# A change to a kernel

A Trainium2 kernel in raw Bass. Each change is traced through the code before it is run; then its result is given, and at the end why.

## The inputs

From the reference program:

~~~python
kernel_name = 'mk_gnn_ffn_d2_gnn_r8_e9f0b8'
~~~

The reference program's inputs, by name, type and shape:

~~~text
x: float32 [6250, 256]
src: int32 [100000]
dst: int32 [100000]
edge_weight: float32 [100000]
L0_gnn_W1: float32 [256, 256]
L0_gnn_al1: float32 [2, 128]
L0_gnn_ar1: float32 [2, 128]
L0_gnn_b1: float32 [2, 128]
L0_gnn_W2: float32 [256, 256]
L0_gnn_al2: float32 [1, 256]
L0_gnn_ar2: float32 [1, 256]
L0_gnn_b2: float32 [1, 256]
L0_ffn_Wg: float32 [256, 8]
L0_ffn_bg: float32 [8]
L0_ffn_W1: float32 [8, 256, 512]
L0_ffn_b1: float32 [8, 512]
L0_ffn_W2: float32 [8, 512, 256]
L0_ffn_b2: float32 [8, 256]
L1_gnn_W1: float32 [256, 256]
L1_gnn_b1: float32 [256]
L1_gnn_W2: float32 [256, 256]
L1_gnn_b2: float32 [256]
L1_gnn_gamma: float32 [256]
L1_gnn_beta: float32 [256]
L1_ffn_Wr: float32 [256, 8]
L1_ffn_br: float32 [8]
L1_ffn_W1: float32 [8, 256, 512]
L1_ffn_b1: float32 [8, 512]
L1_ffn_W2: float32 [8, 512, 256]
L1_ffn_b2: float32 [8, 256]
L1_ffn_gamma: float32 [256]
L1_ffn_beta: float32 [256]
~~~

## The kernel

This version passes the check below. Parts that the changes do not touch are left out, as marked.

~~~python
import concourse.bass as bass
from concourse import mybir
from contextlib import ExitStack
F32 = mybir.dt.float32
BF16 = mybir.dt.bfloat16
I32 = mybir.dt.int32
I16 = mybir.dt.int16
ALU = mybir.AluOpType
ACT = mybir.ActivationFunctionType
AX = mybir.AxisListType
N, D, E = 6250, 256, 100000
HALVES = D // 128
TILE, GROUP_TILES, WIN = 128, 8, 80
GE = TILE * GROUP_TILES
GROUPS = -(-E // GE)
EP = GROUPS * GE
TILES = EP // TILE
# ... lines 18 to 50 left out
    def sb(self, name, shape, dt=F32):
        return self.ctx.enter_context(self.nc.sbuf_tensor(f"{self.name}_{name}", shape, dt))
# ... lines 53 to 64 left out
def plan_steps(nc, io, keep, dram):
    with Phase(nc, "plan") as ph:
# ... lines 67 to 76 left out
        ones = ph.sb("ones", [128, GROUPS])
# ... lines 78 to 101 left out
        def _(sp):
            sp.dma_start(first[:, :], io["first_dst"].to_broadcast([128, GROUPS])).then_inc(loaded, 16)
            sp.dma_start(last[:, :], io["last_dst"].to_broadcast([128, GROUPS])).then_inc(loaded, 16)
# ... lines 105 to 116 left out
            sp.dma_start(keep["n0B"][:, :], dram["n0f"].to_broadcast([128, STEP_TAB])).then_inc(tabs, 16)
# ... lines 118 to 128 left out
            pool.iota(winx[:, :], pattern=[[1, WIN]], base=0, channel_multiplier=0)
            pool.drain().then_inc(iotas, 1)
        @block.vector
        def _(dve):
            dve.wait_ge(iotas, 1)
            dve.tensor_copy(gidx[:, :], gidxi[:, :])
            dve.tensor_copy(step[:, :], stepi[:, :])
            dve.tensor_copy(lanef[:, :], lane[:, :])
            dve.tensor_copy(keep["winx"][:, :], winx[:, :])
            dve.memset(ones[:, :], 1.0)
            dve.wait_ge(loaded, 80)
            assert WIN == 80 and NP // 16 < 1024
            dve.tensor_copy(firstf[:, :], first[:, :])
            dve.tensor_tensor(span[:, :], last[:, :], first[:, :], ALU.subtract)
            dve.drain()
            dve.tensor_scalar(last[:, :], span[:, :], 4, None, ALU.arith_shift_right)
            dve.drain()
            dve.tensor_scalar(span[:, :], last[:, :], 205.0, None, ALU.mult)
            dve.drain()
            dve.tensor_scalar(last[:, :], span[:, :], 10, None, ALU.arith_shift_right)
            dve.drain()
            dve.tensor_scalar(windows[:, :], last[:, :], 1.0, None, ALU.add)
            dve.drain()
            dve.tensor_tensor_scan(ends[:, :], ones[:, :], windows[:, :], 0.0, ALU.mult, ALU.add)
            dve.drain()
            dve.tensor_tensor(starts[:, :], ends[:, :], windows[:, :], ALU.subtract)
            dve.drain()
            for c in range(2):
                dve.tensor_scalar(pick[:, :], starts[:, :], step[:, c:c + 1], None, ALU.is_le, ALU.add,
                                  accum_out=g1[:, c:c + 1])
                dve.drain()
                dve.tensor_scalar(g1[:, c:c + 1], g1[:, c:c + 1], 1.0, None, ALU.subtract)
                dve.drain()
                dve.scalar_tensor_tensor(pick[:, :], gidx[:, :], g1[:, c:c + 1], firstf[:, :], ALU.is_equal,
                                         ALU.mult, accum_out=fg[:, c:c + 1])
                dve.drain()
                dve.scalar_tensor_tensor(pick[:, :], gidx[:, :], g1[:, c:c + 1], starts[:, :], ALU.is_equal,
                                         ALU.mult, accum_out=sg[:, c:c + 1])
                dve.drain()
            dve.tensor_tensor(sg[:, :], step[:, :], sg[:, :], ALU.subtract)
            dve.drain()
            dve.scalar_tensor_tensor(n0[:, :], sg[:, :], float(WIN), fg[:, :], ALU.mult, ALU.add)
            dve.drain()
            dve.tensor_scalar(n0[:, :], n0[:, :], float(NP), None, ALU.min)
            dve.drain()
            dve.tensor_copy(n0i[:, :], n0[:, :])
            dve.tensor_copy(gi[:, :], g1[:, :])
            dve.tensor_scalar(nit[:, :], ends[0:1, GROUPS - 1:GROUPS], float(GROUPS) + 0.5,
                              float(LONG_LOOPS - LOOPS), ALU.is_gt, ALU.mult)
            dve.drain()
            dve.tensor_scalar(niti[:, :], nit[:, :], float(LOOPS), None, ALU.add)
            dve.drain()
            dve.tensor_copy(keep["n0tab"][:, STEP_TAB:STEP_TAB + 1], niti[:, :])
            dve.drain().then_inc(made, 1)
            dve.tensor_tensor(reset[:, :], dst[:, :], prev[:, :], ALU.not_equal)
            dve.tensor_copy(dst16[:, :], dst[:, 0:GE])
            dve.drain()
            dve.tensor_scalar(reset[:, :], reset[:, :], -BIG, None, ALU.mult)
            dve.drain().then_inc(made, 1)
            dve.tensor_copy(keep["dst"][:, :], dsti[:, :])
            dve.wait_ge(cols_in, 32)
            dve.tensor_scalar(keep["ew"][:, :], keep["ew"][:, :], 0.0, None, ALU.max)
            dve.wait_ge(tabs, 48)
            dve.tensor_scalar(keep["nodeB"][:, :], keep["n0B"][:, :], lanef[:, 0:1], None, ALU.add)
            dve.drain()
def edge_walk(nc, keep, dram, name, table, heads):
    H, gat = max(heads, 1), heads > 0
    RW = D + heads
    acc, sums = keep["acc"], keep["sums"]
    with Phase(nc, name) as ph:
        Z = [ph.sb(f"rows{k}", [128, GROUP_TILES, RW]) for k in range(UNROLL)]
        idx = [ph.sb(f"idx{k}", [128, GROUP_TILES], I32) for k in range(UNROLL)]
        dloc = ph.sb("dloc", [128, GROUP_TILES])
        S0 = [ph.sb(f"hot{k}", [128, GROUP_TILES, WIN]) for k in range(2)]
        S = [[ph.sb(f"whot{k}_{h}", [128, GROUP_TILES, WIN]) for h in range(H)] for k in range(2)]
        if gat:
            dstB = [ph.sb(f"dstB{k}", [WIN, GE], I16) for k in range(2)]
            erw = [ph.sb(f"erw{k}", [WIN, 3 * H], BF16) for k in range(2)]
            R = [ph.sb(f"reset{k}", [H, GE + 1]) for k in range(2)]
            S0T = [ph.sb(f"hotT{k}", [WIN, GE], BF16) for k in range(2)]
# ... lines 209 to 219 stand in the diff
            fx = ph.sb("fx", [H, H])
            fs = ph.sb("fs", [H, 1])
            ones = ph.sb("ones", [H, 128])
            onesb = ph.sb("onesb", [1, 128], BF16)
            psE = ph.ps("el_rows", [H, GE])
            psC = [ph.ps(f"cols{k}", [128, 512]) for k in range(2)]
            ident = keep["ident"]
        else:
            ones = ph.sb("ones", [128, 1])
# ... lines 229 to 237 stand in the diff
        def turns(eng):
            return eng.value_load(keep["n0tab"][0:1, STEP_TAB:STEP_TAB + 1], min_val=LOOPS, max_val=LONG_LOOPS)
        def walk(eng, a, b, c):
            n = turns(eng)
            if a:
                a(0, 0)
            for stage, s in ((a, 1), (b, 0)):
                if stage:
                    stage(s, s)
            with eng.Fori(0, n) as i:
                for j in range(UNROLL):
                    for stage, lag in ((b, 1), (a, 2), (c, 0)):
                        if stage:
                            stage(i * UNROLL + (j + lag), (j + lag) % UNROLL)
            if b:
                b(n * UNROLL + 1, 1)
            for s in (0, 1):
                if c:
                    c(n * UNROLL + s, s)
        if gat:
            @block.sync
            def _(sp):
                def load(s, k):
                    g = sp.value_load(keep["gtab"][0:1, bass.ds(s, 1)], min_val=0, max_val=GROUPS - 1)
                    n0 = sp.value_load(keep["n0tab"][0:1, bass.ds(s, 1)], min_val=0, max_val=NP)
                    sp.wait_ge(cols2, s + 1)
                    sp.sem_inc(sp_tick, 1)
                    sp.dma_start(dstB[k % 2][:, :], dram["dst16"][bass.ds(g, 1), :].to_broadcast([WIN, GE])) \
                      .then_inc(inputs[k % 2], 16)
                    sp.dma_start(R[k % 2][:, :], dram["reset"][bass.ds(g, 1), :].to_broadcast([H, GE + 1])) \
                      .then_inc(inputs[k % 2], 16)
                    sp.dma_start(erw[k % 2][:, :], dram[f"er{heads}"][bass.ds(n0, WIN), :]) \
                      .then_inc(inputs[k % 2], 16)
                walk(sp, load, None, None)
        @block.gpsimd
        def _(pool):
            def gather(s, k):
                pool.wait_ge(rows_used6, s + 1)
                pool.wait_ge(idx_ready, s + 1)
                pool.sem_inc(pool_tick, 1)
                for t in range(GROUP_TILES):
                    pool.indirect_dma_start(
                        out=Z[k][:, t, :], out_offset=None, in_=table,
                        in_offset=bass.IndirectOffsetOnAxis(ap=idx[k][:, t:t + 1], axis=0),
                        bounds_check=N - 1, oob_is_err=False).then_inc(gathered[k], 16)
            walk(pool, gather, None, None)
        @block.scalar
        def _(act):
            def copy_idx(s, k):
                g = act.value_load(keep["gtab"][0:1, bass.ds(s, 1)], min_val=0, max_val=GROUPS - 1)
                act.activation(idx[k % UNROLL][:, :], keep["src"][:, bass.ds(g * GROUP_TILES, GROUP_TILES)],
                               ACT.Copy).then_inc(idx_ready, 1)
            def a(s, k):
# ... lines 291 to 300 stand in the diff
                act.wait_ge(rows_used6, s + (UNROLL - 1))
                for h in range(H):
                    for t in range(GROUP_TILES):
# ... lines 304 to 311 stand in the diff
        @block.tensor
        def _(pe):
            pe.sem_inc(rows_used6, UNROLL)
            pe.sem_inc(el_rows2, 2)
            if gat:
                pe.sem_inc(cols2, 2)
            pe.wait_ge(consts, 1)
            def a(s, k, turn):
                pe.wait_ge(gathered[k], turn * (16 * GROUP_TILES))
                if not gat:
                    pe.sem_inc(el_rows2, 1)
                    return
                pe.wait_ge(fscan1, s + 1)
                for t in range(GROUP_TILES):
                    last = pe.transpose(psE[:, t * TILE:(t + 1) * TILE], Z[k][:, t, D:D + H], ident[:, :])
                last.then_inc(el_rows2, 1)
# ... lines 328 to 346 stand in the diff
                pe.wait_ge(hot_ready, s + 1)
                pe.wait_ge(part_used2, s + 1)
                for h in range(HALVES):
                    for t in range(GROUP_TILES):
                        pe.matmul(P[q][:, h * WIN:(h + 1) * WIN], Z[k][:, t, h * 128:(h + 1) * 128],
                                  S[q][h % H][:, t, :], start=t == 0, stop=t == GROUP_TILES - 1)
                for t in range(GROUP_TILES):
                    if gat:
                        last = pe.matmul(P[q][0:H, HALVES * WIN:(HALVES + 1) * WIN], W[q][:, t * H:(t + 1) * H], S0[q][:, t, :],
                                         start=t == 0, stop=t == GROUP_TILES - 1)
                    else:
                        last = pe.matmul(P[q][0:1, HALVES * WIN:(HALVES + 1) * WIN], ones[:, :], S[q][0][:, t, :],
                                         start=t == 0, stop=t == GROUP_TILES - 1)
                last.then_inc(rows_used6, 1)
            n = turns(pe)
            a(0, 0, 1)
            a(1, 1, 1)
            if gat:
                b(0, 0, 1)
            with pe.Fori(0, n) as i:
                for j in range(UNROLL):
                    if gat:
                        b(i * UNROLL + (j + 1), (j + 1) % UNROLL, None)
                    a(i * UNROLL + (j + 2), (j + 2) % UNROLL, i + (1 + (j + 2) // UNROLL))
                    c(i * UNROLL + j, j, None)
            if gat:
                b(n * UNROLL + 1, 1, None)
            c(n * UNROLL, 0, None)
            c(n * UNROLL + 1, 1, None)
        @block.vector
# ... lines 377 to 382 stand in the diff
            dve.memset(ones[:, :], 1.0)
            dve.drain().then_inc(consts, 1)
            dve.memset(acc[:, :, :], 0.0)
            dve.memset(sums[:, :], 0.0)
            def a(s, k, turn):
                q = k % 2
                dve.wait_ge(inputs[q], turn)
                dve.tensor_scalar(S0T[q][:, :], dstB[q][:, :], keep["nodeB"][0:WIN, bass.ds(s, 1)], None, ALU.is_equal)
                dve.wait_ge(el_rows2, s + 3)
                dve.tensor_tensor_scan(Fm[:, :], R[q][:, 0:GE], psE[:, :], Bm[1 - q][:, GE - 1:GE],
                                       ALU.add, ALU.max)
                dve.drain().then_inc(fscan1, 1)
                dve.tensor_tensor_scan(Bm[q][:, GE - 1::-1], R[q][:, GE:0:-1], Fm[:, GE - 1::-1], -BIG,
                                       ALU.add, ALU.max)
                dve.drain()
                dve.tensor_scalar(diag[q][:, 0:H], ident[0:H, 0:H], Bm[1 - q][:, GE - 1:GE], None, ALU.mult)
                dve.tensor_scalar(diag[q][:, H:2 * H], ident[0:H, 0:H], Bm[q][:, 0:1], None, ALU.mult)
                dve.drain().then_inc(scans, 1)
            def b(s, k, turn):
                q = k % 2
                g = dve.value_load(keep["gtab"][0:1, bass.ds(s, 1)], min_val=0, max_val=GROUPS - 1)
                cols = bass.ds(g * GROUP_TILES, GROUP_TILES)
                dve.tensor_scalar(dloc[:, :], keep["dst"][:, cols], keep["n0B"][:, bass.ds(s, 1)], None,
                                  ALU.subtract)
                dve.drain()
                dve.wait_ge(rows_used6, s + (UNROLL - 1))
# ... lines 409 to 425 stand in the diff
                    dve.tensor_tensor(S[q][0][:, :, :], S0[q][:, :, :],
                                      keep["ew"][:, cols].unsqueeze(2).to_broadcast([128, GROUP_TILES, WIN]),
                                      ALU.mult).then_inc(hot_ready, 1)
            def c(s, k, turn):
                q = k % 2
                n0 = dve.value_load(keep["n0tab"][0:1, bass.ds(s, 1)], min_val=0, max_val=NP)
                first, win = bass.ds(n0, 1), bass.ds(n0, WIN)
                if gat:
                    dve.wait_ge(w_ready, s + 1)
                    w = W[q][:, 8 * H:9 * H]
                    wf = w.unsqueeze(2) if H == HALVES else w.unsqueeze(2).to_broadcast([128, HALVES, 1])
                    dve.tensor_tensor(acc[:, :, first], acc[:, :, first], wf, ALU.mult)
                    dve.scalar_tensor_tensor(fx[:, :], W[q][0:H, 8 * H:9 * H], 1.0, ident[0:H, 0:H], ALU.mult,
                                             ALU.mult, accum_out=fs[:, :])
                    dve.drain()
                    dve.tensor_scalar(sums[0:H, first], sums[0:H, first], fs[:, 0:1], None, ALU.mult)
                if gat:
                    dve.drain()
                dve.wait_ge(rows_used6, s + (UNROLL + 1))
                dve.tensor_tensor(acc[:, :, win], acc[:, :, win],
                                  P[q][:, 0:HALVES * WIN].rearrange("p (h n) -> p h n", h=HALVES), ALU.add)
                dve.tensor_tensor(sums[0:H, win], sums[0:H, win], P[q][0:H, HALVES * WIN:(HALVES + 1) * WIN], ALU.add)
                dve.drain().then_inc(part_used2, 1)
            n = turns(dve)
            if gat:
                a(0, 0, 48)
                a(1, 1, 48)
            b(0, 0, None)
            with dve.Fori(0, n) as i:
                for j in range(UNROLL):
                    b(i * UNROLL + (j + 1), (j + 1) % UNROLL, None)
                    if gat:
                        a(i * UNROLL + (j + 2), (j + 2) % UNROLL, i * (24 * UNROLL) + 48 * (1 + (j + 2) // 2))
                    c(i * UNROLL + j, j, None)
            b(n * UNROLL + 1, 1, None)
            c(n * UNROLL, 0, None)
            c(n * UNROLL + 1, 1, None)
def layer_norm_stats(dve, x, stats, mv):
    for t in range(CT):
        dve.bn_stats(stats[:, t, :], x[:, t, :])
    dve.drain()
    for t in range(CT):
        dve.bn_aggr(mv[:, t, :], stats[:, t, :])
    dve.drain()
    dve.tensor_scalar(mv[:, :, 1:2], mv[:, :, 1:2], LN_EPS, None, ALU.add)
def normalise(dve, out, x, mv, rstd):
    dve.reciprocal(rstd[:, :], mv[:, :, 1])
    dve.drain()
    for t in range(CT):
        dve.tensor_scalar(out[:, t, :], x[:, t, :], mv[:, t, 0:1], rstd[:, t:t + 1], ALU.subtract, ALU.mult)
def rows_to_features(pe, out, rows, ident):
    for h in range(HALVES):
        for t in range(CT):
            last = pe.transpose(out[h][:, t * NT:(t + 1) * NT], rows[:, t, h * 128:(h + 1) * 128],
                                ident[0:NT, 0:NT])
    return last
def features_to_rows(pe, out, feats, ident):
    for t in range(CT):
        for h in range(HALVES):
            last = pe.transpose(out[t // 2][:, (t % 2) * D + h * 128:(t % 2) * D + (h + 1) * 128],
                                feats[:, h, t * NT:(t + 1) * NT], ident[:, :])
    return last
def chunk_rows(ap, c):
    return ap[bass.ds(c * CH, CH), :].rearrange("(t p) w -> p t w", p=NT)
def attention_rows(nc, io, keep, dram, layer, heads):
    H, first = heads, layer == 1
    RW, AW = D + H, D + 2 * H
    acc, sums, ident = keep["acc"], keep["sums"], keep["ident"]
    table, erd = dram[f"z{heads}"], dram[f"er{heads}"]
    with Phase(nc, f"rows{layer}") as ph:
        Waug = ph.sb("w", [128, HALVES, AW])
        attn = ph.sb("attn", [128, 2, D])
        prod = ph.sb("prod", [128, HALVES, 2, D])
        hT = [ph.sb(f"hT{k}", [128, HALVES, CH]) for k in range(2)]
        z = [ph.sb(f"z{k}", [NT, CT, AW]) for k in range(2)]
        parts = [ph.sb(f"parts{k}", [NT, CT, 3 * H], BF16) for k in range(2)]
        r1 = ph.sb("r1", [NT, CT, H])
        r2 = ph.sb("r2", [NT, CT, H])
        zero = ph.sb("zero", [WIN, 3 * H], BF16)
        if first:
# ... lines 506 to 533 left out
        def _(sp):
            sp.sem_inc(stored2, 2)
            sp.dma_start(Waug[:, :, 0:D], io[f"W{layer}"].rearrange("(k p) n -> p k n", p=128)).then_inc(w_in, 16)
            for c, a in enumerate((f"al{layer}", f"ar{layer}")):
                sp.dma_start(attn[:, c, :], io[a].to_broadcast([128, D])).then_inc(w_in, 16)
# ... lines 539 to 568 left out
        def _(act):
# ... lines 570 to 578 left out
            with act.Fori(0, TURNS) as i:
                for k in range(2):
# ... lines 581 to 586 left out
                    for hf in range(HALVES):
                        last = act.activation(hT[k][:, hf, :], psT[hf][:, 0:CH], ACT.Copy) if first else \
                            act.activation(hT[k][:, hf, :], scaled[:, hf, :], ACT.Relu, bias=bcol[:, hf:hf + 1])
# ... lines 590 to 594 left out
                    for t in range(CT):
                        last = act.activation(z[k][:, t, :], psZ[t][:, 0:AW], ACT.Copy)
# ... lines 597 to 625 left out
        def _(dve):
            dve.wait_ge(w_in, weights_in)
            for hf in range(HALVES):
                dve.tensor_tensor(prod[:, hf, :, :], Waug[:, hf:hf + 1, 0:D].to_broadcast([128, 2, D]),
                                  attn[:, :, :], ALU.mult)
            dve.drain()
            for hf in range(HALVES):
                for a in range(2):
                    dve.tensor_reduce(Waug[:, hf, D + a * H:D + (a + 1) * H],
                                      prod[:, hf, a, :].rearrange("p (h d) -> p h d", h=H), axis=AX.X, op=ALU.add)
# ... lines 636 to 655 left out
            def back(i, k):
                c = i * 2 + k
                dve.wait_ge(z_ready, c + 1)
                er = z[k][:, :, RW:AW]
                p = [parts[k][:, :, q * H:(q + 1) * H] for q in range(3)]
                dve.tensor_copy(p[0], er)
                dve.drain()
                dve.tensor_tensor(r1[:, :, :], er, p[0], ALU.subtract)
# ... lines 664 to 666 left out
                dve.tensor_tensor(r2[:, :, :], r1[:, :, :], p[1], ALU.subtract)
# ... lines 668 to 674 left out
def after_attention(nc, io, keep, dram):
    acc, sums, ident = keep["acc"], keep["sums"], keep["ident"]
    with Phase(nc, "post") as ph:
        bcol = ph.sb("bcol", [128, HALVES])
        ones = ph.sb("ones", [1, 128])
        Wg = ph.sb("wg", [128, HALVES, EXPERTS])
        bg = ph.sb("bg", [NT, EXPERTS])
        before = ph.sb("before", [NT, EXPERTS, EXPERTS])
# ... lines 683 to 707 left out
        def _(sp):
            sp.sem_inc(stored2, 2)
            for t, a in ((bcol[:, :], io["b_gat2"]), (Wg[:, :, :], io["Wg"].rearrange("(k p) n -> p k n", p=128)),
                         (bg[:, :], io["bg"].to_broadcast([NT, EXPERTS])), (before[:, :, :], io["before"])):
# ... lines 712 to 729 left out
        def _(act):
            act.wait_ge(w_in, 64)
            with act.Fori(0, CHUNKS) as c:
# ... lines 733 to 739 left out
                for hf in range(HALVES):
                    last = act.activation(hT[:, hf, :], psT[hf][:, 0:CH], ACT.Copy)
                last.then_inc(hT_ready, 1)
        @block.tensor
        def _(pe):
            pe.wait_ge(consts, 1)
            pe.wait_ge(w_in, 64)
            with pe.Fori(0, TURNS) as i:
                for k in range(2):
                    c = i * 2 + k
                    pe.wait_ge(rs_ready, c + 1)
                    pe.matmul(psB[:, 0:CH], ones[:, :], rs[:, :], start=True, stop=True).then_inc(rsb_ready, 1)
# ... lines 752 to 762 left out
        def _(dve):
            dve.memset(ones[:, :], 1.0)
# ... lines 765 to 771 left out
            with dve.Fori(0, TURNS) as i:
                for k in range(2):
# ... lines 774 to 793 left out
                    dve.tensor_tensor(sc[:, :, :], psG[:, 0:CT * EXPERTS].rearrange("p (t e) -> p t e", e=EXPERTS),
                                      bg[:, :].unsqueeze(1).to_broadcast([NT, CT, EXPERTS]), ALU.add)
                    dve.drain()
                    four = [NT, CT, EXPERTS, EXPERTS]
                    other = sc[:, :, :].unsqueeze(2).to_broadcast(four)
                    own = sc[:, :, :].unsqueeze(3).to_broadcast(four)
# ... lines 800 to 802 left out
                    dve.tensor_tensor(tie[:, :, :, :], tie[:, :, :, :],
                                      before[:, :, :].unsqueeze(1).to_broadcast(four), ALU.mult)
# ... lines 805 to 807 left out
                    dve.tensor_reduce(rank[:, :, :], cmp[:, :, :, :], axis=AX.X, op=ALU.add)
# ... lines 809 to 811 left out
def dispatch(nc, io, keep, dram):
    TT = CHUNKS * CT
    with Phase(nc, "disp") as ph:
        mask = keep["mask"]
        tri = ph.sb("tri", [NT, NT])
        ones = ph.sb("ones", [NT, NT])
# ... lines 818 to 833 left out
        names = "tri_in counted slots rows_in0 rows_in1 scattered0 scattered1 idx_ready sent2 tick tab iot ptick".split()
        (tri_in, counted, slots, rows_in0, rows_in1, scattered0, scattered1, idx_ready, sent2, tick, tab, iot,
# ... lines 836 to 853 left out
        def _(pool):
            pool.iota(lane[:, :], pattern=[[0, 1]], base=0, channel_multiplier=1).then_inc(iot, 1)
            pool.wait_ge(slots, 1)
            with pool.Fori(0, TURNS) as i:
                for k in range(2):
                    pool.wait_ge(rows_in[k], i * 16 + 16)
                    pool.wait_ge(idx_ready, i * 2 + (k + 1))
                    pool.sem_inc(ptick, 1)
                    for q in range(2):
                        for t in range(CT):
                            pool.indirect_dma_start(
                                out=dram["hs"], out_offset=bass.IndirectOffsetOnAxis(
                                    ap=idx[k][:, q * CT + t:q * CT + t + 1], axis=0),
# ... lines 867 to 878 left out
        def _(pe):
# ... lines 880 to 883 left out
            pe.matmul(psS[:, 0:TT * EXPERTS], ones[:, :], flat, start=True, stop=True).then_inc(counted, 1)
        @block.vector
        def _(dve):
            dve.memset(ones[:, :], 1.0)
# ... lines 888 to 897 left out
            dve.tensor_reduce(cnt[:, :], tot[:, :, :], axis=AX.X, op=ALU.add)
            dve.drain()
            dve.tensor_tensor(run[:, :, :], run[:, :, :], tot[:, :, :], ALU.subtract)
# ... lines 901 to 904 left out
            dve.tensor_tensor(upto[:, :], upto[:, :], cnt[:, :], ALU.subtract)
# ... lines 906 to 910 left out
            dve.tensor_tensor(off[:, :], bend[:, :], blk[:, :], ALU.subtract)
# ... lines 912 to 914 left out
            dve.scalar_tensor_tensor(off[:, :], off[:, :], float(BLOCK), upto[:, :], ALU.mult, ALU.subtract)
# ... lines 916 to 923 left out
            dve.tensor_tensor(pos[:, :, :], pos[:, :, :], off[:, :].unsqueeze(1).to_broadcast([NT, TT, EXPERTS]),
# ... lines 925 to 931 left out
            dve.tensor_reduce(slot[:, 0, :], pos[:, :, :], axis=AX.X, op=ALU.max)
            dve.tensor_reduce(slot[:, 1, :], hi[:, :, :], axis=AX.X, op=ALU.min)
# ... lines 934 to 938 left out
            with dve.Fori(0, TURNS) as i:
                for k in range(2):
                    dve.wait_ge(sent2, i * 2 + (k + 1))
                    dve.tensor_copy(idx[k][:, :].rearrange("p (q t) -> p q t", q=2),
                                    keep["slot"][:, :, bass.ds((i * 2 + k) * CT, CT)]).then_inc(idx_ready, 1)
def experts(nc, io, keep, dram):
    ident = keep["ident"]
    BT = BLOCK // 128
    with Phase(nc, "exp") as ph:
# ... lines 948 to 969 left out
        def _(sp):
            with sp.Fori(0, turns(sp)) as i:
                for k in range(2):
# ... lines 973 to 984 left out
                    sp.dma_start(b2[k][:, :], io["ffn_b2"][one, :].to_broadcast([128, D])).then_inc(ins[k], 16)
# ... lines 986 to 998 left out
        def _(act):
            with act.Fori(0, turns(act)) as i:
                for k in range(2):
                    b = i * 2 + k
                    act.wait_ge(tr_done, b + 1)
                    act.activation(hT[k][:, :, :], psT[:, :].rearrange("p (h n) -> p h n", h=HALVES), ACT.Copy) \
# ... lines 1005 to 1052 left out
def combine(nc, io, keep, dram):
    with Phase(nc, "comb") as ph:
# ... lines 1055 to 1061 left out
        names = ("x1_in0 x1_in1 y_in0 y_in1 idx_ready used2 var_ready std_ready h2_ready store0 store1 stored2 tick "
                 "ptick").split()
        (x1_in0, x1_in1, y_in0, y_in1, idx_ready, used2, var_ready, std_ready, h2_ready, store0, store1, stored2,
# ... lines 1065 to 1080 left out
        def _(pool):
            with pool.Fori(0, TURNS) as i:
                for k in range(2):
                    pool.wait_ge(used2, i * 2 + (k + 1))
                    pool.wait_ge(idx_ready, i * 2 + (k + 1))
                    pool.sem_inc(ptick, 1)
                    for q in range(2):
                        for t in range(CT):
                            pool.indirect_dma_start(
                                out=ya[k][:, q, t, :], out_offset=None, in_=dram["ys"],
                                in_offset=bass.IndirectOffsetOnAxis(ap=idx[k][:, q * CT + t:q * CT + t + 1], axis=0),
                                bounds_check=SLOTS - 1, oob_is_err=False).then_inc(y_in[k], 16)
        @block.scalar
        def _(act):
            with act.Fori(0, TURNS) as i:
                for k in range(2):
                    act.wait_ge(used2, i * 2 + (k + 1))
                    act.dma_start(x1[k][:, :, :], chunk_rows(dram["x1"], i * 2 + k)).then_inc(x1_in[k], 16)
                    act.activation(idx[k][:, :].rearrange("p (q t) -> p q t", q=2),
                                   keep["slot"][:, :, bass.ds((i * 2 + k) * CT, CT)], ACT.Copy).then_inc(idx_ready, 1)
# ... lines 1101 to 1121 left out
def update_nodes(nc, io, keep, dram):
    acc, sums, ident = keep["acc"], keep["sums"], keep["ident"]
    with Phase(nc, "update") as ph:
# ... lines 1125 to 1129 left out
        ones = ph.sb("ones", [1, 128])
# ... lines 1131 to 1146 left out
        def _(sp):
            sp.sem_inc(stored1, 1)
            for t, s in ((W1[:, :, :], io["gnn_W1"].rearrange("(k p) n -> p k n", p=128)),
                         (W2[:, :, :], io["gnn_W2"].rearrange("(k p) n -> p k n", p=128)),
                         (b1[:, :], io["gnn_b1"]), (b2[:, :], io["gnn_b2"].to_broadcast([NT, D])),
                         (gamma[:, :], io["gnn_gamma"].to_broadcast([NT, D])),
                         (beta[:, :], io["gnn_beta"].to_broadcast([NT, D]))):
# ... lines 1154 to 1170 left out
        def _(act):
            act.wait_ge(w_in, 96)
            with act.Fori(0, CHUNKS) as c:
# ... lines 1174 to 1181 left out
                for hf in range(HALVES):
                    last = act.activation(acc[:, hf, bass.ds(c * CH, CH)], psT[hf][:, 0:CH], ACT.Copy)
                last.then_inc(hT_ready, 1)
        @block.tensor
        def _(pe):
            pe.wait_ge(consts, 1)
            pe.wait_ge(w_in, 96)
            with pe.Fori(0, CHUNKS) as c:
                pe.wait_ge(rs_ready, c + 1)
                pe.matmul(psB[:, 0:CH], ones[:, :], rs[:, :], start=True, stop=True).then_inc(rsb_ready, 1)
# ... lines 1192 to 1206 left out
        def _(dve):
            dve.memset(ones[:, :], 1.0)
# ... lines 1209 to 1211 left out
            with dve.Fori(0, CHUNKS) as c:
# ... lines 1213 to 1223 left out
                for t in range(0, CT, 2):
                    dve.tensor_tensor(y[:, t:t + 2, :], psR[t // 2][:, :].rearrange("p (t d) -> p t d", d=D),
                                      b2[:, :].unsqueeze(1).to_broadcast([NT, 2, D]), ALU.add)
# ... lines 1227 to 1234 left out
                dve.tensor_tensor(y[:, :, :], yn[:, :, :], gamma[:, :].unsqueeze(1).to_broadcast(wide), ALU.mult)
                dve.drain()
                dve.tensor_tensor(yn[:, :, :], y[:, :, :], beta[:, :].unsqueeze(1).to_broadcast(wide), ALU.add)
# ... lines 1238 to 1248 left out
def pick_experts(nc, io, keep, dram):
    acc, ident = keep["acc"], keep["ident"]
    with Phase(nc, "route") as ph:
        Wr = ph.sb("wr", [128, HALVES, EXPERTS])
        br = ph.sb("br", [1, EXPERTS])
        before = ph.sb("before", [1, EXPERTS, EXPERTS])
# ... lines 1255 to 1261 left out
        ones = ph.sb("ones", [1, 128])
# ... lines 1263 to 1273 left out
        def _(pe):
# ... lines 1275 to 1280 left out
            pe.matmul(ps[:, 64:66], ones[:, :], tw[:, :], start=True, stop=True).then_inc(bc, 1)
# ... lines 1282 to 1288 left out
        def _(dve):
            dve.memset(ones[:, :], 1.0)
            dve.tensor_reduce(mean[:, :], acc[:, :, 0:N], axis=AX.X, op=ALU.add)
            dve.drain()
            dve.tensor_scalar(mean[:, :], mean[:, :], 1.0 / N, None, ALU.mult).then_inc(mean_ready, 1)
            def softmax(x, w, turn, out):
                dve.tensor_reduce(m[:, :], x, axis=AX.X, op=ALU.max)
                dve.drain()
                dve.tensor_scalar(x, x, m[:, 0:1], None, ALU.subtract)
# ... lines 1298 to 1300 left out
                dve.tensor_reduce(s[:, :], y, axis=AX.X, op=ALU.add)
# ... lines 1302 to 1321 left out
            other, own = rw[:, :].unsqueeze(1).to_broadcast(three), rw[:, :].unsqueeze(2).to_broadcast(three)
# ... lines 1323 to 1329 left out
            dve.tensor_reduce(load[:, :], cmp[:, :, :], axis=AX.X, op=ALU.add)
            dve.drain()
            for q in range(2):
# ... lines 1333 to 1337 left out
                dve.tensor_reduce(tw[:, q:q + 1], ex[:, :], axis=AX.X, op=ALU.add)
                dve.tensor_reduce(ti[:, q:q + 1], sc[:, :], axis=AX.X, op=ALU.add)
# ... lines 1340 to 1346 left out
def batch_ffn(nc, io, keep, dram, out):
    acc, ident = keep["acc"], keep["ident"]
    with Phase(nc, "ffn") as ph:
# ... lines 1350 to 1372 left out
        def _(sp):
# ... lines 1374 to 1381 left out
            sp.dma_start(gamma[:, :], io["out_gamma"].to_broadcast([NT, D])).then_inc(w_in, 16)
            sp.dma_start(beta[:, :], io["out_beta"].to_broadcast([NT, D])).then_inc(w_in, 16)
# ... lines 1384 to 1439 left out
        def _(dve):
# ... lines 1441 to 1449 left out
            with dve.Fori(0, CHUNKS) as c:
# ... lines 1451 to 1461 left out
                dve.tensor_tensor(y[:, :, :], yn[:, :, :], gamma[:, :].unsqueeze(1).to_broadcast(wide), ALU.mult)
                dve.drain()
                dve.tensor_tensor(yn[:, :, :], y[:, :, :], beta[:, :].unsqueeze(1).to_broadcast(wide), ALU.add)
# ... lines 1465 to 1531 left out
def host_layout(v):
# ... lines 1533 to 1543 left out
    before = np.tril(np.ones((EXPERTS, EXPERTS), np.float32), -1)
    return {
        "x": arr(np.concatenate([v["x"], np.zeros((NP - N, D), v["x"].dtype)])),
        "src_cols": arr(src.reshape(TILES, TILE).T), "ew_cols": arr(ew.reshape(TILES, TILE).T),
        "dst_cols": arr(dst[:EP].reshape(TILES, TILE).T),
# ... lines 1549 to 1556 left out
        "upper": np.triu(np.ones((NT, NT), np.float32), 1),
# ... lines 1558 to 1580 left out
~~~

## The check

Each version is built for the chip and then run in the instruction-level simulator with its race detector on. The run must end, and the outputs must be finite and agree with the reference within bounds. A version can fail by a data race, a semaphore race, a deadlock, NaN or inf, wrong values, a read of memory that it has not written, or a refusal by the build. The simulator fills memory that was never written with NaN and refuses most reads of bytes that still belong to an earlier tile.

## Change 1, to the kernel above

~~~diff
--- before.py
+++ after.py
@@ -209,11 +209,11 @@
             Fm = ph.sb("fmax", [H, GE])
             Bm = [ph.sb(f"smax{k}", [H, GE]) for k in range(2)]
             diag = [ph.sb(f"diag{k}", [H, 2 * H]) for k in range(2)]
-            SW = 20 * H
-            small = [ph.sb(f"small{k}", [128, SW]) for k in range(2)]
+            B0, M0 = 9 * 3 * H, (9 * 3 + 8) * H
+            er = ph.sb("er", [128, 9 * H])
             X = ph.sb("x", [128, 18 * H])
             L = ph.sb("l", [128, 18 * H])
-            Dd = ph.sb("d", [128, 9 * H])
+            Dd = [ph.sb(f"d{k}", [128, 9 * H]) for k in range(2)]
             below = ph.sb("below", [128, 9 * H])
             clamped = ph.sem("clamped")
             W = [ph.sb(f"w{k}", [128, 9 * H]) for k in range(2)]
@@ -229,9 +229,9 @@
         P = [ph.ps(f"part{k}", [128, 512]) for k in range(2)]
         gathered = [ph.sem(f"gathered{k}") for k in range(UNROLL)]
         inputs = [ph.sem(f"inputs{k}") for k in range(2)]
-        (idx_ready, rows_used6, el_rows2, fscan1, scans, cols2, small2, x_ready, w_ready, hot_ready,
+        (idx_ready, rows_used6, el_rows2, fscan1, scans, cols2, cols_used2, x_ready, w_ready, hot_ready,
          part_used2, sp_tick, pool_tick) = (ph.sem(n) for n in (
-             "idx_ready", "rows_used6", "el_rows2", "fscan1", "scans", "cols2", "small2", "x_ready",
+             "idx_ready", "rows_used6", "el_rows2", "fscan1", "scans", "cols2", "cols_used2", "x_ready",
              "w_ready", "hot_ready", "part_used2", "sp_tick", "pool_tick"))
         consts = ph.sem("consts")
         block = ph.block()
@@ -291,10 +291,8 @@
                 act.wait_ge(el_rows2, s + 3)
                 copy_idx(s + UNROLL, k)
             def b(s, k):
-                act.wait_ge(cols2, s + 3)
-                act.activation(small[k % 2][:, :], psC[k % 2][:, 0:SW], ACT.Copy).then_inc(small2, 1)
                 act.wait_ge(x_ready, s + 1)
-                act.activation(below[:, :], Dd[:, :], ACT.Relu).then_inc(clamped, 1)
+                act.activation(below[:, :], Dd[k % 2][:, :], ACT.Relu).then_inc(clamped, 1)
                 act.wait_ge(clamped, s + 1)
                 act.activation(W[k % 2][:, :], below[:, :], ACT.Exp, scale=-1.0).then_inc(w_ready, 1)
                 act.wait_ge(w_ready, s + 1)
@@ -304,8 +302,6 @@
                         last = act.activation(S[k % 2][h][:, t, :], S0[k % 2][:, t, :], ACT.Copy,
                                               scale=W[k % 2][:, t * H + h:t * H + h + 1])
                 last.then_inc(hot_ready, 1)
-            if gat:
-                act.sem_inc(small2, 2)
             for s in range(UNROLL):
                 copy_idx(s, s)
             walk(act, a, b if gat else None, None)
@@ -328,19 +324,15 @@
             def b(s, k, turn):
                 q, p = k % 2, psC[k % 2]
                 pe.wait_ge(scans, s + 1)
-                pe.wait_ge(small2, s + 1)
+                pe.wait_ge(cols_used2, s + 1)
                 for t in range(GROUP_TILES):
-                    for part in range(3):
-                        pe.matmul(p[:, t * H:(t + 1) * H], S0T[q][:, t * TILE:(t + 1) * TILE],
-                                  erw[q][:, part * H:(part + 1) * H], start=part == 0, stop=part == 2)
-                for c in range(2):
-                    for part in range(3):
-                        pe.matmul(p[:, (8 + c) * H:(9 + c) * H], onesb[:, :],
-                                  erw[q][0:1, part * H:(part + 1) * H], start=part == 0, stop=part == 2)
+                    pe.matmul(p[:, t * 3 * H:(t + 1) * 3 * H], S0T[q][:, t * TILE:(t + 1) * TILE], erw[q][:, :],
+                              start=True, stop=True)
+                pe.matmul(p[:, 8 * 3 * H:B0], onesb[:, :], erw[q][0:1, :], start=True, stop=True)
                 for t in range(GROUP_TILES):
-                    pe.transpose(p[:, (10 + t) * H:(11 + t) * H], Bm[q][:, t * TILE:(t + 1) * TILE],
+                    pe.transpose(p[:, B0 + t * H:B0 + (t + 1) * H], Bm[q][:, t * TILE:(t + 1) * TILE],
                                  ident[0:H, 0:H])
-                pe.matmul(p[:, 18 * H:20 * H], ones[:, :], diag[q][:, :], start=True, stop=True) \
+                pe.matmul(p[:, M0:M0 + 2 * H], ones[:, :], diag[q][:, :], start=True, stop=True) \
                   .then_inc(cols2, 1)
             def c(s, k, turn):
                 q = k % 2
@@ -377,6 +369,7 @@
         def _(dve):
             if gat:
                 dve.sem_inc(fscan1, 1)
+                dve.sem_inc(cols_used2, 2)
                 dve.memset(Bm[1][:, GE - 1:GE], -BIG)
                 dve.memset(onesb[:, :], 1.0)
             dve.sem_inc(part_used2, 2)
@@ -409,17 +402,23 @@
                 dve.tensor_tensor(S0[q][:, :, :], keep["winx"][:, :].unsqueeze(1).to_broadcast([128, GROUP_TILES, WIN]),
                                   dloc[:, :].unsqueeze(2).to_broadcast([128, GROUP_TILES, WIN]), ALU.is_equal)
                 if gat:
-                    dve.wait_ge(small2, s + 3)
+                    dve.wait_ge(cols2, s + 3)
+                    dve.tensor_reduce(er[:, :].rearrange("p (t h) -> p t h", h=H),
+                                      psC[q][:, 0:B0].rearrange("p (t c h) -> p t h c", c=3, h=H), axis=AX.X,
+                                      op=ALU.add)
+                    dve.drain()
                     el = Z[k][:, :, D:D + H]
-                    sm = small[q]
                     dve.tensor_tensor(X[:, 0:8 * H].rearrange("p (t h) -> p t h", h=H), el,
-                                      sm[:, 0:8 * H].rearrange("p (t h) -> p t h", h=H), ALU.add)
-                    dve.tensor_tensor(X[:, 8 * H:18 * H], sm[:, 10 * H:20 * H], sm[:, 0:10 * H], ALU.add)
-                    dve.drain()
+                                      er[:, 0:8 * H].rearrange("p (t h) -> p t h", h=H), ALU.add)
+                    dve.tensor_tensor(X[:, 8 * H:16 * H], psC[q][:, B0:M0], er[:, 0:8 * H], ALU.add)
+                    dve.tensor_tensor(X[:, 16 * H:18 * H].rearrange("p (c h) -> p c h", c=2),
+                                      psC[q][:, M0:M0 + 2 * H].rearrange("p (c h) -> p c h", c=2),
+                                      er[:, 8 * H:9 * H].unsqueeze(1).to_broadcast([128, 2, H]), ALU.add)
+                    dve.drain().then_inc(cols_used2, 1)
                     dve.scalar_tensor_tensor(L[:, :], X[:, :], 0.2, X[:, :], ALU.mult, ALU.max)
                     dve.drain()
-                    dve.tensor_tensor(Dd[:, 0:8 * H], L[:, 8 * H:16 * H], L[:, 0:8 * H], ALU.subtract)
-                    dve.tensor_tensor(Dd[:, 8 * H:9 * H], L[:, 17 * H:18 * H], L[:, 16 * H:17 * H], ALU.subtract) \
+                    dve.tensor_tensor(Dd[q][:, 0:8 * H], L[:, 8 * H:16 * H], L[:, 0:8 * H], ALU.subtract)
+                    dve.tensor_tensor(Dd[q][:, 8 * H:9 * H], L[:, 17 * H:18 * H], L[:, 16 * H:17 * H], ALU.subtract) \
                        .then_inc(x_ready, 1)
                 else:
                     dve.drain()
~~~

### Trace

1. The hunks in order.
   - Buffers: `small` and `SW` go. `B0 = 27*H`, `M0 = 35*H` and `er` [128, 9H] come in, and `Dd` becomes two buffers.
   - Semaphores: `small2` is replaced by `cols_used2`.
   - ScalarE `b`: the wait on `cols2` and the copy of `psC` go; the Relu reads `Dd[k % 2]`.
   - ScalarE start: its `sem_inc(small2, 2)` goes.
   - TensorE `b`: it waits on `cols_used2`. Per tile, three accumulating matmuls become one of width 3H. The two `onesb` groups become one matmul, and the transposes and the `diag` matmul move to `B0` and `M0`.
   - VectorE start: `sem_inc(cols_used2, 2)`.
   - VectorE `b`: it waits on `cols2`, reduces `psC` into `er`, builds `X` from `psC` and `er`, increments `cols_used2` and writes `Dd[q]`.

2. Leftover names and space. The code of `edge_walk` outside the diff is printed, and no remaining line names `small`, `small2` or `SW`. SBUF loses 40H floats per partition and gains 18H, so it shrinks. The last `psC` column is 37H. The tensor has 512 fp32 columns, one 2 KiB bank, and `S[q][h % H]` over two halves suggests H of 1 or 2, hence at most 74 columns.

3. Is the matmul layout right? `S0T[q][:, t*TILE:(t+1)*TILE]` is [80, 128] and `erw[q][:, :]` is [80, 3H], both bf16, giving [128, 3H] at `t*3H`. Tile 7 ends at 24H. The `onesb` matmul ([1,128] with [1,3H]) fills 24H to 27H, which is `B0`. Transposes fill 27H to 35H, which is `M0`, and `diag` fills 35H to 37H. There are no gaps or overlaps.

4. Can `start=True` wipe something? The Trainium skill's PSUM page says that such a matmul clears the has-written bits of the whole bank, not the data. Every group is now a single matmul, so none adds to an earlier partial sum. That question ends there.

5. The reduction. `psC[q][:, 0:B0]` viewed as `"p (t c h) -> p t h c"` has shape [128, 9, H, 3]. `parts` stores part q at `q*H:(q+1)*H`, so the inner order c then h matches. Summing the last axis gives [128, 9, H], the shape given to `er`. A passing line already reduces a four-dimensional operand: `dve.tensor_reduce(rank[:, :, :], cmp[:, :, :, :], axis=AX.X, op=ALU.add)`. The PSUM page allows VectorE to read PSUM, and both sides are fp32. Three bf16 parts summed in fp32 give what the PSUM accumulation gave, to rounding.

6. The values of `X`. The old columns 0:8H were `el + sm[0:8H]`; now `er[0:8H]`. The old 8H:16H were `sm[10H:18H] + sm[0:8H]`; now `psC[B0:M0] + er[0:8H]`. The old last 2H added `sm[18H:20H]` to `sm[8H:10H]`, whose two halves came from identical matmuls; now `er[8H:9H]` is broadcast over c. All agree. Each new add has one PSUM input and one SBUF input, so the limit of one PSUM tensor input for VectorE holds.

7. VectorE's own hazards. `er` is written, then `dve.drain()`, then read. `X` is written in three disjoint pieces, then drained, then read for `L`, then drained. The next step's `er` and `X` writes follow drains after the previous reads, and `L` of step s is read by the `Dd` subtractions before the next step's drains. `er`, `X` and both `Dd` buffers are filled entirely before use.

8. Can TensorE overwrite `psC[q]` while VectorE reads it? `cols_used2` starts at 2. Step 0 needs 1 and step 1 needs 2. Step 2 needs 3, so VectorE's `dve.drain().then_inc(cols_used2, 1)` of step 0 must have fired, after all four reads of `psC`. Step 50 needs 51, which means 49 drains, steps 0 to 48. The last step n*UNROLL+1 follows the same count. A neighbouring step uses the other bank, so a bank conflict is also excluded.

9. Does VectorE read `psC` too early? `cols2` is raised by 2 at the start and by 1 on the last matmul of each `b`. Step 0 waits for 3, step 1 for 4. The skill's TensorE page says matmuls complete in program order, so the last one covers the earlier writes to the bank.

10. Which orders went with ScalarE's copy? Formerly the copy for step s ran after the Relu of step s-1, and VectorE's `small2` wait therefore protected the single `Dd`. Is `Dd` still safe? VectorE's order is b(s+1), a(s+2), c(s), b(s+2). b(1) writes `Dd[1]` while the Relu of step 0 may read `Dd[0]`. b(2) writes `Dd[0]` only after c(0) has passed `dve.wait_ge(w_ready, s + 1)`, met by the Exp of step 0, which waits on `clamped` from that Relu. The same holds in a middle trip: b(20) follows c(18). In the epilogue b(n*UNROLL+1) follows c(n*UNROLL-1), the previous user of that parity.

11. `W` and `below`. The Exp of step s+2 overwrites `W[q]` after `x_ready` reaches s+3. That comes from VectorE b(s+2), which lies after VectorE c(s) and after `rows_used6` reaches s+2+UNROLL-1. With the initial UNROLL, this means TensorE c(0..s) completed, so its reads of `W[q]` are over. `below` is rewritten only after ScalarE's own `w_ready` wait.

12. The inputs. SP's load waits `cols2 >= s + 1`, hence TensorE b(s-2) is complete and `erw[q]` is free. VectorE's writes of `S0T`, `Bm` and `diag` follow the `inputs` wait of that load. `Z[k]` is read by VectorE after `cols2 >= s + 3`, and TensorE b(s) follows a(s), which waited on `gathered[k]`. A later gather needs `rows_used6` from c(s), which needs `hot_ready`, which needs `x_ready`; the read is before that.

13. Is there a cycle? TensorE b(0) and b(1) need scans 1 and 2, supplied by VectorE a(0) and a(1), and pass the initial 2. VectorE b(0) needs TensorE b(0). TensorE a(2) needs `fscan1` 3, present after a(1). VectorE a(2) needs `el_rows2` 5, supplied by it. TensorE b(2) needs VectorE b(0), long done. ScalarE b(0) needs only VectorE b(0) and initial `rows_used6`. The waits point backward in steps.

14. Semaphore races: `cols_used2` is raised only by VectorE, in queue order, and only TensorE waits on it. `cols2` remains raised by TensorE alone.

15. No fault survives. The riskiest new access is VectorE's write of `Dd[q]` without the old copy's order; it is closed by `dve.wait_ge(w_ready, s + 1)` in c. The forecast is that this version passes.

Verdict before the run: it passes the check (chance of passing: 91 in 100).

### Result

The version passed the check.

## Why change 1 passed

A near version failed with a data race:

~~~text
RaceCondition: Single-core race (core 0)
WRITE(walk1_d) without proper synchronization with prior op READ(walk1_d) which is Activation instruction #115, but this WRITE is only synchronized with Activation instructions through #108.
Prior Instruction I-1259 : ACT Activation wait:S[walk1_s_x_ready]>=1 out=[dt.float32@walk1_below_set:[[18, 128], [1, 18]]] in=[dt.float32@walk1_d_set:[[18, 128], [1, 18]], 0, 1, 0] func=ActivationFunctionType.Relu  update:S[walk1_s_clamped]++1
Current Instruction I-2218 : DVE TensorTensor out=[dt.float32@walk1_d_set:[[18, 128], [1, 16]]] in=[dt.float32@walk1_l_set+16:[[36, 128], [1, 16]], dt.float32@walk1_l_set:[[36, 128], [1, 16]]] op=AluOpType.subtract 
~~~

From that version to this one:

~~~diff
--- before.py
+++ after.py
@@ -214,5 +214,5 @@
             X = ph.sb("x", [128, 18 * H])
             L = ph.sb("l", [128, 18 * H])
-            Dd = ph.sb("d", [128, 9 * H])
+            Dd = [ph.sb(f"d{k}", [128, 9 * H]) for k in range(2)]
             below = ph.sb("below", [128, 9 * H])
             clamped = ph.sem("clamped")
@@ -293,5 +293,5 @@
             def b(s, k):
                 act.wait_ge(x_ready, s + 1)
-                act.activation(below[:, :], Dd[:, :], ACT.Relu).then_inc(clamped, 1)
+                act.activation(below[:, :], Dd[k % 2][:, :], ACT.Relu).then_inc(clamped, 1)
                 act.wait_ge(clamped, s + 1)
                 act.activation(W[k % 2][:, :], below[:, :], ACT.Exp, scale=-1.0).then_inc(w_ready, 1)
@@ -418,6 +418,6 @@
                     dve.scalar_tensor_tensor(L[:, :], X[:, :], 0.2, X[:, :], ALU.mult, ALU.max)
                     dve.drain()
-                    dve.tensor_tensor(Dd[:, 0:8 * H], L[:, 8 * H:16 * H], L[:, 0:8 * H], ALU.subtract)
-                    dve.tensor_tensor(Dd[:, 8 * H:9 * H], L[:, 17 * H:18 * H], L[:, 16 * H:17 * H], ALU.subtract) \
+                    dve.tensor_tensor(Dd[q][:, 0:8 * H], L[:, 8 * H:16 * H], L[:, 0:8 * H], ALU.subtract)
+                    dve.tensor_tensor(Dd[q][:, 8 * H:9 * H], L[:, 17 * H:18 * H], L[:, 16 * H:17 * H], ALU.subtract) \
                        .then_inc(x_ready, 1)
                 else:
~~~

The weak point is `Dd`. Before the change, ScalarE's `psC` copy for a step stood in its queue behind the previous step's Relu, and VectorE waited for it with `dve.wait_ge(small2, s + 3)`. That wait also kept VectorE from overwriting `Dd` too early. The change removes the copy and waits on `cols2`, which TensorE alone raises.

The near version kept one `Dd`. In its message the READ is the Relu with `wait:S[walk1_s_x_ready]>=1`, so step 0. The WRITE is the subtraction into the same `walk1_d`, likely in `b(1)`: VectorE runs `b(0)`, `a(2)`'s predecessor `b(1)`, `a(2)`, `c(0)`, so nothing before `b(1)`'s write waits for that Relu.

With `Dd = [ph.sb(f"d{k}", [128, 9 * H]) for k in range(2)]` and `Dd[q]`, `b(1)` writes the other buffer. `Dd[0]` is next written in `b(2)`, after `c(0)` has passed `dve.wait_ge(w_ready, s + 1)`; that value comes from the Exp, which waits on the Relu's `clamped`.

The rule comes from the message and the code: a buffer written again needs a wait that its last reader on the other engine must precede.

On a chip. No chip run of this version is shown, and a pass in the simulator leaves that open.

The trace in hindsight. The forecast was right; step 10 decided it, naming the lost `small2` order and the `w_ready` line that replaces it.

False words:
- Step 6, "Each new add has one PSUM input and one SBUF input": the first adds `el` and `er`, both in SBUF; two of the three read PSUM. The limit still holds.
- Step 8, "all four reads of `psC`": there are three, the reduction and two adds.
- Step 13, "needs only VectorE b(0) and initial `rows_used6`": ScalarE's b also waits on its own `clamped` and `w_ready`. "The waits point backward in steps": `dve.wait_ge(cols2, s + 3)` needs TensorE's b of the same step.

Step 5 took the part order from `parts`, whose store is left out; the removed `part * H` slices show it. The pass settles the doubts in the checker.

To carry over. When a change removes a copy and its semaphore between two engines, list every buffer that this wait also protected, and check for each that another wait, or a second buffer together with a later wait, keeps the next write behind the last read.
